# Reordering of the third unit's products, sums and combinations across the tensor, vector, scalar and GpSimd streams, with small moves in the second and general units

A Trainium2 kernel in raw Bass, reviewed for correctness before it was run.

## The reference

~~~python
import numpy as np
import jax
import jax.numpy as jnp
def _softmax(x, axis=-1):
    return jax.nn.softmax(x, axis=axis)
def _gelu(x):
    return jax.nn.gelu(x, approximate=True)
def _silu(x):
    return jax.nn.silu(x)
def _sigmoid(x):
    return jax.nn.sigmoid(x)
def _layernorm(x, axis=-1, eps=1e-05):
    m = jnp.mean(x, axis=axis, keepdims=True)
    v = jnp.var(x, axis=axis, keepdims=True)
    return (x - m) / jnp.sqrt(v + eps)
def _scatter_add(tgt, idx, src, axis=0):
    return tgt.at[idx].add(src)
def _segment_sum(src, seg, n):
    return jax.ops.segment_sum(src, seg, n)
kernel_name = 'mk_cond_resid_d2_seqx_r4_571936'
def setup_inputs(seed: int=0):
    np.random.seed(seed)
    _w = jnp.asarray
    def _rec_inputs():
        import jax
        import jax.numpy as jnp
        _rk = jax.random.key(seed)
        x = 7.22e-05 + 1 * jax.random.normal(jax.random.fold_in(_rk, 1), (8, 256, 1024), jnp.float32)
        _lenS = 256 - jax.random.randint(jax.random.fold_in(_rk, 7), (8,), 0, max(1, 256 // 4) + 1, jnp.int32)
        _lenS2 = 256 - jax.random.randint(jax.random.fold_in(_rk, 8), (8,), 0, max(1, 256 // 4) + 1, jnp.int32)
        itok_B_2_6 = jax.random.randint(jax.random.fold_in(_rk, 11), (8,), 2, 7, jnp.int32)
        itok_B_1_7 = jax.random.randint(jax.random.fold_in(_rk, 12), (8,), 1, 8, jnp.int32)
        return (x, itok_B_2_6, itok_B_1_7)
    x, itok_B_2_6, itok_B_1_7 = _rec_inputs()
    def _L0_cond_setup():
        import jax, jax.numpy as jnp
        import numpy as np
        B, N, H, F = (4, 128, 1024, 2752)
        L, R, RANK = (1, 16, 16)
        SCALE = 0.5
        key = jax.random.key(seed)
        ks = jax.random.split(key, 12)
        nrm = lambda k, shape, fan: jax.random.normal(k, shape, jnp.float32) * fan ** (-0.5)
        inp = {'x': jax.random.normal(ks[0], (B, N, H), jnp.float32), 'W_gate': nrm(ks[1], (F, H), H), 'W_up': nrm(ks[2], (F, H), H), 'W_down': nrm(ks[3], (H, F), F), 'A_gate': nrm(ks[4], (L, R, RANK, H), H), 'B_gate': nrm(ks[5], (L, R, F, RANK), RANK), 'A_up': nrm(ks[6], (L, R, RANK, H), H), 'B_up': nrm(ks[7], (L, R, F, RANK), RANK), 'A_down': nrm(ks[8], (L, R, RANK, F), F), 'B_down': nrm(ks[9], (L, R, H, RANK), RANK), 'lora_indices': jax.random.randint(ks[10], (B,), 0, R), 'layer_idx': 0}
        return inp
    _L0_cond_all = _L0_cond_setup()
    _L0_cond_in = {k: v for k, v in _L0_cond_all.items() if k in ('W_gate', 'W_up', 'W_down', 'A_gate', 'B_gate', 'A_up', 'B_up', 'A_down', 'B_down')}
    del _L0_cond_all
    def _L1_cond_setup():
        import jax, jax.numpy as jnp
        import numpy as np
        B, S, D_IN, D_OUT = (4, 512, 1024, 1024)
        N_ADAPTERS, MAX_RANK = (8, 16)
        key = jax.random.key(seed)
        ks = jax.random.split(key, 7)
        x = jax.random.normal(ks[0], (B, S, D_IN), dtype=jnp.float32)
        weight = jax.random.normal(ks[1], (D_OUT, D_IN), dtype=jnp.float32) * (1.0 / np.sqrt(D_IN))
        bias = jax.random.normal(ks[2], (D_OUT,), dtype=jnp.float32) * 0.01
        lora_a_weights = jax.random.normal(ks[3], (N_ADAPTERS, MAX_RANK, D_IN), dtype=jnp.float32) * (1.0 / np.sqrt(D_IN))
        lora_b_weights = jax.random.normal(ks[4], (N_ADAPTERS, D_OUT, MAX_RANK), dtype=jnp.float32) * 0.02
        scaling_factors = jax.random.uniform(ks[5], (N_ADAPTERS,), dtype=jnp.float32, minval=0.5, maxval=2.0)
        adapter_id = jax.random.randint(ks[6], (B,), 0, N_ADAPTERS, dtype=jnp.int64)
        return {'x': x, 'weight': weight, 'bias': bias, 'lora_a_weights': lora_a_weights, 'lora_b_weights': lora_b_weights, 'scaling_factors': scaling_factors, 'adapter_id': adapter_id}
    _L1_cond_all = _L1_cond_setup()
    _L1_cond_in = {k: v for k, v in _L1_cond_all.items() if k in ('weight', 'bias', 'lora_a_weights', 'lora_b_weights', 'scaling_factors')}
    del _L1_cond_all
    return {'x': x, 'itok_B_2_6': itok_B_2_6, 'itok_B_1_7': itok_B_1_7, 'L0_cond_W_gate': _L0_cond_in['W_gate'], 'L0_cond_W_up': _L0_cond_in['W_up'], 'L0_cond_W_down': _L0_cond_in['W_down'], 'L0_cond_A_gate': _L0_cond_in['A_gate'], 'L0_cond_B_gate': _L0_cond_in['B_gate'], 'L0_cond_A_up': _L0_cond_in['A_up'], 'L0_cond_B_up': _L0_cond_in['B_up'], 'L0_cond_A_down': _L0_cond_in['A_down'], 'L0_cond_B_down': _L0_cond_in['B_down'], 'L1_cond_weight': _L1_cond_in['weight'], 'L1_cond_bias': _L1_cond_in['bias'], 'L1_cond_lora_a_weights': _L1_cond_in['lora_a_weights'], 'L1_cond_lora_b_weights': _L1_cond_in['lora_b_weights'], 'L1_cond_scaling_factors': _L1_cond_in['scaling_factors']}
def reference(x, itok_B_2_6, itok_B_1_7, L0_cond_W_gate, L0_cond_W_up, L0_cond_W_down, L0_cond_A_gate, L0_cond_B_gate, L0_cond_A_up, L0_cond_B_up, L0_cond_A_down, L0_cond_B_down, L1_cond_weight, L1_cond_bias, L1_cond_lora_a_weights, L1_cond_lora_b_weights, L1_cond_scaling_factors):
    import jax
    import jax.numpy as jnp
    def _L0_cond_ref(x, W_gate, W_up, W_down, A_gate, B_gate, A_up, B_up, A_down, B_down, lora_indices, layer_idx):
        import jax, jax.numpy as jnp
        import numpy as np
        B, N, H, F = (4, 128, 1024, 2752)
        L, R, RANK = (1, 16, 16)
        SCALE = 0.5
        def lora_add(base, inp, A, B):
            Ab = A[layer_idx][lora_indices]
            Bb = B[layer_idx][lora_indices]
            t = jnp.einsum('bri,bni->bnr', Ab, inp)
            return base + jnp.einsum('bor,bnr->bno', Bb, t) * SCALE
        gate = lora_add(jnp.einsum('bnh,fh->bnf', x, W_gate), x, A_gate, B_gate)
        up = lora_add(jnp.einsum('bnh,fh->bnf', x, W_up), x, A_up, B_up)
        act = jax.nn.silu(gate) * up
        down = lora_add(jnp.einsum('bnf,hf->bnh', act, W_down), act, A_down, B_down)
        return down
    def _L1_cond_ref(x, weight, bias, lora_a_weights, lora_b_weights, scaling_factors, adapter_id):
        import jax, jax.numpy as jnp
        import numpy as np
        B, S, D_IN, D_OUT = (4, 512, 1024, 1024)
        N_ADAPTERS, MAX_RANK = (8, 16)
        base = jnp.einsum('bsi,oi->bso', x, weight) + bias
        a_sel = lora_a_weights[adapter_id]
        b_sel = lora_b_weights[adapter_id]
        scale = scaling_factors[adapter_id]
        low = jnp.einsum('bsi,bri->bsr', x, a_sel)
        delta = jnp.einsum('bsr,bor->bso', low, b_sel)
        return base + scale[:, None, None] * delta
    x = x + _L0_cond_ref(x, L0_cond_W_gate, L0_cond_W_up, L0_cond_W_down, L0_cond_A_gate, L0_cond_B_gate, L0_cond_A_up, L0_cond_B_up, L0_cond_A_down, L0_cond_B_down, itok_B_2_6, 0)
    x = x + _L1_cond_ref(x, L1_cond_weight, L1_cond_bias, L1_cond_lora_a_weights, L1_cond_lora_b_weights, L1_cond_scaling_factors, itok_B_1_7)
    return x
_drawn_inputs = setup_inputs
def setup_inputs(seed=0):
    import zlib
    import numpy as np
    out = dict(_drawn_inputs(seed))
    spreads = {}
    factors = {'L1_cond_bias': 8.0, 'L1_cond_scaling_factors': 2.951}
    for name, (base, spread) in spreads.items():
        noise = np.random.default_rng([zlib.crc32(name.encode()), seed]).standard_normal(out[name].shape)
        drawn = base * np.exp(spread * noise) if base else spread * noise
        out[name] = jnp.asarray(drawn.astype(out[name].dtype))
    for name, factor in factors.items():
        out[name] = (out[name] * factor).astype(out[name].dtype)
    return out
~~~

## The kernel before

This version passed the check below.

Parts that the change does not touch are left out, as marked.

~~~python
from contextlib import ExitStack
import concourse.bass as bass
from concourse import mybir
F32 = mybir.dt.float32
F32R = mybir.dt.float32r
ACT = mybir.ActivationFunctionType
ALU = mybir.AluOpType
P = 128
Q = 32
NQ = P // Q
KT = 8
KP = KT // 2
TT = 512
T = 1024
HALVES = 2
RAW = 3
RING = 4
USES = {"P1": ["A11"], "P2": ["A12"], "P3": ["S4"], "P4": ["A22"], "P5": ["S1"], "P6": ["S2"], "P7": ["S3"],
        "N": ["N"], "C": ["S"], "D": [], "A0": [], "A1": [], "E11": [], "E21": [], "E12": [], "E22": [],
        "c1": ["A11"], "c": ["A12"], "d1": ["A21"], "d": ["A22"]}
MOVES = {"P1": "B11", "P2": "B21", "P3": "B22", "P4": "T4", "P5": "T1", "P6": "T2", "P7": "T3"}
PLAIN = 2
REGIONS = ["B11", "B21", "T2", "B22", "T1", "T3", "T4"]
def build(nc, x, l0_index, l1_index, w_gate, w_up, w_down, a_gate, b_gate, a_up, b_up, a_down, b_down,
          w_out, bias_in, a_out, b_out, scale_in, out):
    NB, NS, H = x.shape
    F = w_gate.shape[0]
    R = a_gate.shape[2]
    HQ = H // NQ
    FB = 256
    FULL = F // P
    UNITS = FULL + 1
    ALL = HALVES * UNITS
    HC = P // 2
    BLOCKS = 11
# ... lines 36 to 38 left out
    act_d = nc.dram_tensor("act_scratch", [UNITS, P, HALVES * T], F32, kind="Internal").ap()
    xt_d = nc.dram_tensor("xt_scratch", [KT, P, HALVES * T], F32, kind="Internal").ap()
    with ExitStack() as ctx:
        def sem(name):
            return ctx.enter_context(nc.semaphore(name))
        base = -(-nc.sbuf_base // 64) * 64
        ctx.enter_context(nc.sbuf_tensor("arena", [P, 212832 // 4], F32))
        def at(name, offset, shape, dtype=F32):
            return nc.alloc_sbuf_tensor_at(name, shape, dtype, offset=base + offset)
        XR = {r: at(f"X_{r}", 16384 * i, [P, 2, KP, TT], F32R) for i, r in enumerate(REGIONS)}
# ... lines 49 to 52 left out
        TG = at("TG", 151552, [P, KT, P])
        TU = at("TU", 155648, [P, KT, P])
# ... lines 55 to 60 left out
        AG = [at(f"AG{p}", 172032 + 4096 * (1 - p), [P, KT, 2, 2, Q], F32R) for p in range(2)]
# ... lines 62 to 65 left out
        TM_HI = (slice(0, 2 * Q), slice(2 * Q, 4 * Q))
        TM_LO = (slice(2 * Q, 3 * Q), slice(0, Q))
        TM_AGAIN = (slice(3 * Q, 4 * Q), slice(Q, 2 * Q))
        BF_HI = ((1, 2, 3), (0, 2, 3))
# ... lines 70 to 72 left out
        ACT_HOMES = [65536, 81920, 131072]
# ... lines 74 to 102 left out
        ps = [ctx.enter_context(nc.psum_tensor(f"ps{j}", [P, T], F32)) for j in range(4)]
# ... lines 104 to 124 left out
                self.sem = sem(name)
                self.names = list(names)
                self.value = {n: i + 1 for i, n in enumerate(self.names)}
                assert len(self.value) == len(self.names)
                self.so_far = 0
            def up(self, name):
                assert self.names[self.so_far] == name, (self.names[self.so_far], name)
                self.so_far += 1
                return self.sem
            def after(self, name):
                return self.value[name]
        def full(U):
            return U // UNITS * FULL + min(U % UNITS + 1, FULL) if U >= 0 else 0
        def half_tile(U):
            return U % UNITS == FULL
        def plain(U):
            return U % UNITS < PLAIN
        def seven(U):
            return U // UNITS * (FULL - PLAIN) + min(max(U % UNITS + 1 - PLAIN, 0), FULL - PLAIN) if U >= 0 else 0
        def seven_half(U):
            return U // UNITS * (UNITS - PLAIN) + max(U % UNITS + 1 - PLAIN, 0) if U >= 0 else 0
        def seven_before(U):
            V = U - 1
            while V >= 0 and (plain(V) or half_tile(V)):
                V -= 1
            return V
        def summed_before(U):
            V = U - 1
            while V >= 0 and plain(V):
                V -= 1
            return V
        def stages_of(u):
            if u == 0:
                return ["c1", "c", "d1", "d", "A0", "A1"]
            if u < PLAIN:
                return ["first", "E11", "E21", "c1", "c", "E12", "d1", "d", "E22"]
            if u == PLAIN:
                return ["P1", "P6", "P5", "P2", "D", "P3", "P7", "P4"]
            if u == FULL:
                return ["P1", "N", "P2", "C"]
            return ["P1", "P6", "P5", "P7", "P2", "D", "P4", "P3"]
        def c11_stage(U):
            return (U, "E11" if plain(U) else "P2")
        def last_stage(U):
            return (U, "E22" if plain(U) else stages_of(U % UNITS)[-1])
        STAGES = []
        for U in range(ALL):
            for s in stages_of(U % UNITS):
                STAGES += [(U - 1, e) for e in ("E11", "E21", "E12", "E22")] if s == "first" else [(U, s)]
        pe_a = Order("pe_a", STAGES)
        ITEMS = [(U, item, s) for U, s in STAGES for item in USES[s]]
        w_at = {(U, item): n for n, (U, item, _) in enumerate(ITEMS)}
        w_hi, w_lo = sem("w_hi"), sem("w_lo")
        first_full = {"G": sem("first_gate"), "U": sem("first_up")}
        x_first_full = {n: sem(f"x_first_full{n}") for n in (2, 4, 6)}
        raw_full = [sem(f"raw_full{j}") for j in range(RAW)]
        tg_full, tu_full = sem("tg_full"), sem("tu_full")
        s_ready = [sem(f"s{j + 1}_ready") for j in range(4)]
        ag_turned, b_turned, bf_hi, bf_lo = (sem(n) for n in ("ag_turned", "b_turned", "bf_hi", "bf_lo"))
        ag_hi, ag_lo = sem("ag_hi"), sem("ag_lo")
        p1_done, silu1_done, silu2_done = (sem(n) for n in ("p1_done", "silu1_done", "silu2_done"))
        q_done, v_done, c22_done, c22d_done, c21_done, c12_done, act1_done, act2_done = (sem(n) for n in (
            "q_done", "v_done", "c22_done", "c22d_done", "c21_done", "c12_done", "act1_done", "act2_done"))
        act_stored = [sem(f"act_stored{c}") for c in range(2)]
        t_kept, t_hi, t_lo, mask_set = (sem(n) for n in ("t_kept", "t_hi", "t_lo", "mask_set"))
        indices_loaded, bias_loaded, scale_loaded, zeros_set, pick_set, pick_ready = (sem(n) for n in (
            "indices_loaded", "bias_loaded", "scale_loaded", "zeros_set", "pick_set", "pick_ready"))
        spilled = sem("spilled")
        SPILL_UNITS = [3, 4, 5, 6, 9, 10, 11, 12]
        def raw_order():
            order = [("x", 0, 0), ("x", 0, 1), ("Ag", 0, 0)]
            for U in range(ALL):
                h, u = divmod(U, UNITS)
                if u == 0:
                    if h == 1:
# ... lines 200 to 239 left out
        RAW_ORDER = raw_order()
# ... lines 241 to 249 left out
        LATER = [("B11", 1), ("B21", 1), ("B12", 1), ("B22", 1), ("T1", 0), ("T2", 0), ("T1", 1), ("T2", 1),
# ... lines 251 to 265 left out
        B_OPEN, B_CLOSE = [], []
# ... lines 267 to 282 left out
        T_ORDER = [i for i in RAW_ORDER if i[0] in ("D", "Bd", "Al", "Wo")]
        t_at = {item: n for n, item in enumerate(T_ORDER)}
        MADE = [i for i in T_ORDER if i not in (("Al",), ("Wo", 1))]
# ... lines 286 to 292 left out
        ACT_TILES = UNITS - 1
        PIECES = [(0, 0), (1, 0), (0, 1), (1, 1)] + [(t, pr) for t in range(2, ACT_TILES) for pr in range(2)]
# ... lines 295 to 309 left out
        C_PAIRS = [2, 0] + [(3, 2, 1, 0)[m % 4] for m in range(2 * KT - 2)]
        A_PAIRS = [3, 1]
# ... lines 312 to 393 left out
        def _(eng):
            V = nc.vector
# ... lines 396 to 402 left out
            def turn_tile(item):
# ... lines 404 to 409 left out
                if kind == "G":
                    if U > 0:
                        wait_w_low(eng, U - 1, "A12")
                        if seven_half(U - 1):
                            eng.wait_ge(s_ready[1], seven_half(U - 1))
                            eng.wait_ge(s_ready[3], seven(U - 1))
                            eng.wait_ge(s_ready[2], seven(U - 1))
                    dst, done = TG, tg_full
                else:
                    if U > 0:
                        wait_w_low(eng, U - 2 if half_tile(U - 1) else U - 1, "A22")
                        if seven(U - 1):
                            eng.wait_ge(s_ready[2], seven(U - 1))
# ... lines 423 to 427 left out
            def s_home_free(U, i):
                if U % UNITS == PLAIN:
                    wait_stage(eng, U - PLAIN, "A1" if i < 3 else "A0")
                V_ = summed_before(U) if i < 3 else seven_before(U)
                if V_ >= 0:
                    name = {1: "S", 2: "N"}[i] if half_tile(V_) else f"S{i}"
                    wait_w_low(eng, V_, name)
            def sums(U, which):
                a11, a12 = parts(TG)
                a21, a22 = parts(TU)
                s1, s2, s3, s4 = (s[:, :, :] for s in s_sum)
                for i in which:
                    s_home_free(U, i)
                    if i == 1:
                        eng.wait_ge(tg_full, U + 1)
                        eng.wait_ge(tu_full, full(U))
                        if seven_half(U - 1):
                            eng.wait_ge(s_ready[1], seven_half(U - 1))
                        V.tensor_tensor(s1, a21, a22, ALU.add).then_inc(s_ready[0], 1)
                    elif i == 2:
                        if seven(U - 1):
                            eng.wait_ge(s_ready[3], seven(U - 1))
                        eng.wait_ge(s_ready[0], seven_half(U))
                        V.tensor_tensor(s2, s1, a11, ALU.subtract).then_inc(s_ready[1], 1)
                    elif i == 3:
                        V.tensor_tensor(s3, a11, a21, ALU.subtract).then_inc(s_ready[2], 1)
                    else:
                        eng.wait_ge(s_ready[1], seven_half(U))
                        V.tensor_tensor(s4, a12, s2, ALU.subtract).then_inc(s_ready[3], 1)
            def sums_half_tile(U):
                a11, a12 = parts(TG)
                eng.wait_ge(tg_full, U + 1)
                s_home_free(U, 1)
                eng.wait_ge(s_ready[1], seven_half(U - 1))
                V.tensor_tensor(s_sum[0][:, :, :], a11, a12, ALU.add).then_inc(s_ready[0], 1)
                s_home_free(U, 2)
                eng.wait_ge(s_ready[3], seven(U - 1))
                V.tensor_scalar(s_sum[1][:, :, :], a11, -1.0, None, ALU.mult).then_inc(s_ready[1], 1)
            def turn_x(item):
# ... lines 467 to 479 left out
                elif h == 1 and n == 4:
                    wait_stage(eng, FULL - 1, "P4")
                dst = xt[n // 4 if kind == "x" else 0]
                V.transpose(dst[:, :, n % 4 * 256:(n % 4 + 1) * 256].rearrange("p k (t i) -> p k t i", i=Q),
# ... lines 484 to 540 left out
            def add_q(U):
                eng.wait_ge(p1_done, seven_half(U))
                eng.wait_ge(act2_done, U)
                wait_stage(eng, U, "P6")
                V.tensor_tensor(qbuf[:, :], p1buf[:, :], bank(U % 2, "b"), ALU.add).then_inc(q_done, 1)
            def add_v(U):
                wait_stage(eng, U, "P7")
                eng.wait_ge(act_stored[1], 16 * U)
                V.tensor_tensor(vbuf[:, :], p1buf[:, :], bank(U % 2, "b"), ALU.add).then_inc(v_done, 1)
                eng.wait_ge(v_done, seven_half(U))
                V.tensor_tensor(vbuf[:, :], vbuf[:, :], bank(U % 2, "c"), ALU.add).then_inc(c22_done, 1)
            def add_v_third(U):
                wait_stage(eng, U, "P5")
                eng.wait_ge(act_stored[1], 16 * U)
                eng.wait_ge(q_done, seven_half(U))
                V.tensor_tensor(vbuf[:, :], qbuf[:, :], bank(U % 2, "c"), ALU.add).then_inc(v_done, 1)
            def add_c22_third(U):
                wait_stage(eng, U, "P7")
                eng.wait_ge(v_done, seven_half(U))
                V.tensor_tensor(vbuf[:, :], vbuf[:, :], bank(U % 2, "b"), ALU.add).then_inc(c22_done, 1)
            def add_c22(U):
                wait_stage(eng, U, "D")
                eng.wait_ge(c22_done, seven(U))
                V.tensor_tensor(vbuf[:, :], vbuf[:, :], bank(U % 2, "d"), ALU.add).then_inc(c22d_done, 1)
            def first_act(U):
                wait_stage(eng, U, "P4")
                eng.wait_ge(act_stored[0], 16 * U)
                before = qbuf if U % UNITS == PLAIN else p1buf
# ... lines 569 to 571 left out
                V.tensor_tensor(c21buf[:, :], c21buf[:, :], s1buf[:, :], ALU.mult).then_inc(act1_done, 1)
            def add_c12(U):
                wait_stage(eng, U, "P3")
                eng.wait_ge(q_done, seven_half(U))
                V.tensor_tensor(qbuf[:, :], qbuf[:, :], bank(U % 2, "c"), ALU.add).then_inc(c12_done, 1)
            def second_act(U):
                rows = slice(0, HC if half_tile(U) else P)
                eng.wait_ge(silu2_done, U + 1)
                if half_tile(U):
                    eng.wait_ge(v_done, seven_half(U))
                else:
                    eng.wait_ge(c22d_done, seven(U))
# ... lines 584 to 599 left out
            def half_tile_second(U):
                c = bank(U % 2, "c")
                wait_stage(eng, U, "C")
                eng.wait_ge(p1_done, seven_half(U))
                eng.wait_ge(act2_done, U)
                V.tensor_tensor(qbuf[0:HC, :], p1buf[0:HC, :], c[0:HC, :], ALU.add).then_inc(q_done, 1)
                eng.wait_ge(act_stored[1], 16 * U)
                V.tensor_tensor(vbuf[0:HC, :], p1buf[HC:P, :], c[HC:P, :], ALU.add).then_inc(v_done, 1)
# ... lines 608 to 610 left out
                    turn_x(("x", 0, 4))
                    turn_x(("x", 0, 5))
                    turn_ag(("Ag", 0, 0))
                else:
                    second_act(U - 1)
                x_low(h, "B11", 1)
                turn_x(("x", h, 6))
                turn_x(("x", h, 7))
                x_low(h, "B12", 1)
                turn_ag(("Ag", h, 1))
                turn_tile(("G", U + 1))
                x_sum(h, "T1", 0)
                x_sum(h, "T2", 0)
                turn_b(("b", h, 0))
                turn_tile(("U", U + 1))
                x_low(h, "T1", 0)
                x_sum(h, "T1", 1)
                x_low(h, "T2", 0)
                for p in range(2):
                    for w in range(2):
                        t_low(h, p, w)
                x_low(h, "T1", 1)
                x_sum(h, "T2", 1)
            def second_unit(U):
                h = U // UNITS
                turn_tile(("G", U + 1))
                turn_tile(("U", U + 1))
                sums(U + 1, (1, 2))
                x_low(h, "T2", 1)
                plain_act1(U - 1)
                plain_act2(U - 1)
                x_sum(h, "T3", 0)
                x_sum(h, "T3", 1)
                turn_b(("b", h, 1))
                plain_act1(U)
                x_sum(h, "T4", 0)
                x_sum(h, "T4", 1)
                sums(U + 1, (4,))
                plain_act2(U)
                x_low(h, "T3", 0)
            def third_unit(U):
                h = U // UNITS
                add_q(U)
                x_low(h, "T3", 1)
                sums(U, (3,))
                add_v_third(U)
                x_low(h, "T4", 0)
                x_low(h, "T4", 1)
                turn_tile(("G", U + 1))
                turn_tile(("U", U + 1))
                sums(U + 1, (1, 2))
                add_c22_third(U)
                add_c22(U)
                sums(U + 1, (3, 4))
                first_act(U)
                add_c12(U)
            def unit(U):
                h, u = divmod(U, UNITS)
                if not plain(U - 1):
                    second_act(U - 1)
                add_q(U)
                turn_tile(("G", U + 1))
                if u + 1 < FULL:
                    turn_tile(("U", U + 1))
                if u % 2:
                    turn_b(("b", h, (u + 1) // 2))
                if u + 1 < FULL:
                    sums(U + 1, (1, 2, 3))
                else:
                    sums_half_tile(U + 1)
                if u in SPILL_UNITS:
                    turn_x(("y", h, SPILL_UNITS.index(u)))
                add_v(U)
                if u + 1 < FULL:
                    sums(U + 1, (4,))
                add_c22(U)
                first_act(U)
                if h == 0 and u in (18, 19):
                    for j in range(2):
                        turn_x(("x", 1, 2 * (u - 18) + j))
                if h == 0 and u == FULL - 1:
                    turn_tile(("G", U + 2))
                if h == 1 and u == FULL - 1:
                    turn_item(("D", 0, 0))
                add_c12(U)
                if h == 0 and u == FULL - 1:
                    turn_x(("x", 1, 4))
                    turn_x(("x", 1, 5))
            def last_unit(U):
                h = U // UNITS
                second_act(U - 1)
                if h == 0:
                    turn_tile(("U", U + 1))
                    x_low(1, "B12", 0)
                    x_low(1, "B11", 0)
                    x_low(1, "B21", 0)
                    turn_ag(("Ag", 1, 0))
                    half_tile_first(U)
                else:
                    turn_item(("D", 0, 1))
                    half_tile_first(U)
                    turn_ad(0)
                half_tile_second(U)
            def turn_item(item):
                n = t_at[item]
                src = take(item)
                dst = turned[n % 2]
                if n == 0:
                    wait_w_low(eng, ALL - 2, "A22")
                    eng.wait_ge(s_ready[2], seven(ALL - 1))
                elif n == 1:
                    wait_w_low(eng, ALL - 1, "A12")
                    for i in range(2):
                        eng.wait_ge(s_ready[i], seven_half(ALL - 1))
                    eng.wait_ge(s_ready[3], seven(ALL - 1))
                else:
# ... lines 727 to 979 left out
        def _(sp):
# ... lines 981 to 1006 left out
            def load_tile(item, w):
                U = item[1]
# ... lines 1009 to 1099 left out
            def load_acc(pr, k):
                wait_stage(sp, ALL - 1, ("P1" if k < 4 else "P2") if pr == 0 else "C")
                sp.dma_start(acc[pr][:, k, :], xt_d[k, :, pr * T:(pr + 1) * T]).then_inc(acc_loaded[pr][k], 16)
            for item in RAW_ORDER:
# ... lines 1104 to 1160 left out
        def _(eng):
            A = nc.scalar
# ... lines 1163 to 1171 left out
            def w_high(U, item):
# ... lines 1173 to 1178 left out
                if item in ("A11", "A12"):
                    eng.wait_ge(tg_full, U + 1)
                elif item in ("A21", "A22"):
                    eng.wait_ge(tu_full, full(U))
                elif item in ("S", "S1", "N", "S2"):
                    eng.wait_ge(s_ready["SN".index(item) if len(item) == 1 else int(item[1]) - 1], seven_half(U))
                else:
                    eng.wait_ge(s_ready[int(item[1]) - 1], seven(U))
                src, hi, _ = w_places(U, item)
                A.activation(hi, src, ACT.Copy).then_inc(w_hi, 1)
            def ag_high(h, p):
                eng.wait_ge(ag_turned, 2 * h + p + 1)
                if h == 1:
                    for item in (("S3", "S4") if p == 0 else ("N", "S")):
                        wait_w_low(eng, FULL - 1 if p == 0 else FULL, item)
                A.activation(AG[p][:, :, :, 0, :], ts[:, :].rearrange("p (k w r) -> p k w r", k=KT, w=2), ACT.Copy
                             ).then_inc(ag_hi, 1)
            X_READY = {"B11": 1, "B21": 1, "B12": 3, "B22": 3}
            X_FREE = {"B11": (FULL, "P1"), "B21": (FULL, "P2"), "T2": (FULL, "C"), "B22": (FULL, "C"),
                      "T1": (FULL - 1, "P5"), "B12": (FULL - 1, "P7"), "T4": (FULL - 1, "P4")}
            def x_high(h, name, kq):
                if name == "T3":
# ... lines 1201 to 1212 left out
            def copy_p1(U):
                wait_stage(eng, U, "P1")
                if U % UNITS == PLAIN:
                    eng.wait_ge(t_lo, U // UNITS * 4 + 4)
# ... lines 1217 to 1224 left out
            def silu_second(U):
                rows = slice(0, HC if half_tile(U) else P)
                if half_tile(U):
                    eng.wait_ge(q_done, seven_half(U))
                else:
                    eng.wait_ge(c12_done, seven(U))
# ... lines 1231 to 1281 left out
                                 ).then_inc(t_hi, 1)
            def first_unit(U):
                h = U // UNITS
                if h == 1:
                    x_high(h, "B22", 0)
                    silu_second(U - 1)
                x_high(h, "B11", 1)
                ag_high(h, 0)
                x_high(h, "B21", 1)
                if h == 1:
                    store_act(U - 1)
                x_high(h, "B12", 1)
                x_high(h, "B22", 1)
                ag_high(h, 1)
                w_high(U + 1, "A11")
                w_high(U + 1, "A12")
                x_high(h, "T1", 0)
                x_high(h, "T2", 0)
                w_high(U + 1, "A21")
                w_high(U + 1, "A22")
                b_high(U)
                x_high(h, "T1", 1)
                for p in range(2):
                    t_keep(h, p)
                for p in range(2):
                    t_high(h, p)
                b_high(U + 1)
            def second_unit(U):
                h = U // UNITS
                silu_first(U - 1)
                silu_plain(U - 1)
                x_high(h, "T2", 1)
                w_high(U + 1, "A11")
                silu_first(U)
                store_act(U - 1)
                w_high(U + 1, "S2")
                silu_plain(U)
                b_high(U + 1)
                w_high(U + 1, "S1")
                x_high(h, "T3", 0)
                x_high(h, "T3", 1)
                w_high(U + 1, "A12")
            def third_unit(U):
                h = U // UNITS
                copy_p1(U)
                w_high(U, "S4")
                store_act(U - 1)
                x_high(h, "T4", 0)
                x_high(h, "T4", 1)
                w_high(U, "S3")
                w_high(U, "A22")
                silu_first(U)
                w_high(U + 1, "A11")
                b_high(U + 1)
                w_high(U + 1, "S2")
                w_high(U + 1, "S1")
                w_high(U + 1, "S3")
            def unit(U):
                h, u = divmod(U, UNITS)
                if not plain(U - 1):
                    silu_second(U - 1)
                copy_p1(U)
                w_high(U, "A12")
                store_act(U - 1)
                w_high(U, "A22")
                w_high(U, "S4")
                if u == FULL - 1:
                    if h == 1:
                        act_high(0, 0)
                w_high(U + 1, "A11")
                b_high(U + 1)
                if u == FULL - 1:
                    if h == 0:
                        x_high(1, "B12", 0)
                    else:
                        act_high(1, 0)
                if u < FULL - 1:
                    w_high(U + 1, "S2")
                    silu_first(U)
                    w_high(U + 1, "S1")
                    w_high(U + 1, "S3")
                else:
                    silu_first(U)
                    w_high(U + 1, "N")
                    w_high(U + 1, "A12")
                    if h == 1:
                        item_high(("D", 0, 0))
# ... lines 1369 to 1371 left out
            def last_unit(U):
# ... lines 1373 to 1384 left out
                if h == 0:
                    w_high(U + 1, "A12")
                    x_high(1, "B21", 0)
                    w_high(U + 1, "A21")
                    w_high(U + 1, "A22")
                else:
                    ad_high(0)
                    act_high(0, 1)
            def act_high(t, pr):
                cols = slice(pr * T, (pr + 1) * T)
                eng.wait_ge(stage_loaded[t % 2], 16 * (t // 2 + 1))
                if t == 0:
                    wait_stage(eng, ALL - 2, "P5")
                elif t == 1:
                    wait_stage(eng, ALL - 2, "P7")
                elif t == 2:
                    wait_stage(eng, ALL - 1, "C")
# ... lines 1402 to 1411 left out
            def item_high(item):
                eng.wait_ge(it_turned, t_at[item] + 1)
                if item[0] == "D":
                    bb = item[1]
                    if bb == 0:
                        wait_stage(eng, ALL - 2, "P4")
                    elif bb == 1:
                        wait_w_low(eng, ALL - 1, "S")
                        eng.wait_ge(v_done, seven_half(ALL - 1))
                        eng.wait_ge(act2_done, ALL)
                        for c in range(2):
# ... lines 1423 to 1500 left out
            w_high(0, "A21")
            w_high(0, "A22")
            ag_rows(eng, raw[n % RAW], raw_full[n % RAW], 1, first_rows)
            x_high(0, "B12", 0)
# ... lines 1505 to 1578 left out
        def _(eng):
            G = nc.gpsimd
# ... lines 1581 to 1597 left out
                assert n == made[0]
                made[0] += 1
                eng.wait_ge(w_hi, n + 1)
                src, hi, low = w_places(U, item)
                G.tensor_tensor(low, src, hi.bitcast(F32), ALU.subtract).then_inc(w_lo, 1)
            def x_low(h, name, kq):
                eng.wait_ge(x_hi.sem, x_hi.after((h, name, kq)))
                G.tensor_tensor(x_home(name, kq, 1), x_source(name, kq), x_home(name, kq, 0).bitcast(F32),
                                ALU.subtract).then_inc(x_lo_p.up((h, name, kq)), 1)
            def ag_low(h, p):
                eng.wait_ge(ag_hi, 2 * h + p + 1)
                G.tensor_tensor(AG[p][:, :, :, 1, :], ts[:, :].rearrange("p (k w r) -> p k w r", k=KT, w=2),
                                AG[p][:, :, :, 0, :].bitcast(F32), ALU.subtract).then_inc(ag_lo, 1)
            def first_unit(U):
                h = U // UNITS
                if h == 0:
                    for item in ("A11", "A12", "A21", "A22"):
                        w_low(U, item)
                else:
                    w_low(U, "A21")
                    w_low(U, "A22")
                x_low(h, "B22", 0)
                ag_low(h, 0)
                x_low(h, "B21", 1)
                x_low(h, "B22", 1)
                ag_low(h, 1)
                for item in ("A11", "A12", "A21", "A22"):
                    w_low(U + 1, item)
                b_low(U)
                b_low(U + 1)
            def second_unit(U):
                w_low(U + 1, "A11")
                w_low(U + 1, "S2")
                w_low(U + 1, "S1")
                b_low(U + 1)
                w_low(U + 1, "A12")
            def third_unit(U):
                for item in ("S4", "S3", "A22"):
                    w_low(U, item)
                w_low(U + 1, "A11")
                b_low(U + 1)
                for item in ("S2", "S1", "S3"):
                    w_low(U + 1, item)
            def b_low(U):
                u = U % UNITS
                eng.wait_ge(bf_hi, U + 1)
                eng.wait_ge(w_lo, made[0])
                for w in range(2):
                    rows = slice(w * Q, (w + 1) * Q)
                    src, dst = b_places(u, w, rows, rows)
                    last = G.tensor_tensor(dst, src, b_rounded(u, rows).bitcast(F32), ALU.subtract)
                last.then_inc(bf_lo, 1)
                eng.wait_ge(bf_lo, U + 1)
            def act_low(t, pr):
                cols = slice(pr * T, (pr + 1) * T)
                eng.wait_ge(act_hi.sem, act_hi.after((t, pr)))
                G.tensor_tensor(acts[t % 3][:, 1, cols], stage[t % 2][:, cols],
                                acts[t % 3][:, 0, cols].bitcast(F32), ALU.subtract
                                ).then_inc(act_lo.up((t, pr)), 1)
            def item_low(item):
                for g in range(2):
                    eng.wait_ge(it_hi.sem, it_hi.after((item, g)))
                    src, hi, low = item_places(item, g)
                    last = G.tensor_tensor(low, src, hi.bitcast(F32), ALU.subtract)
                last.then_inc(it_lo.up(item), 1)
            def ad_low(bb):
                eng.wait_ge(ad_hi, bb + 1)
                G.tensor_tensor(Ad[bb % 2][:, :, :, 1, :], Ad_turned[:, :, :, :],
                                Ad[bb % 2][:, :, :, 0, :].bitcast(F32), ALU.subtract).then_inc(ad_lo, 1)
            def x1_low(pr, k):
                eng.wait_ge(x1_hi, pr * KT + k + 1)
                G.tensor_tensor(X1lo[pr][:, k, :], acc[pr][:, k, :],
                                X1hi[pr][k // 4][:, k % 4, :].bitcast(F32), ALU.subtract).then_inc(x1_lo_p, 1)
            for U in range(ALL):
                h, u = divmod(U, UNITS)
# ... lines 1673 to 1678 left out
                elif u < FULL - 1:
                    for item in ("A12", "A22", "S4"):
                        w_low(U, item)
                    w_low(U + 1, "A11")
                    b_low(U + 1)
                    for item in ("S2", "S1", "S3"):
                        w_low(U + 1, item)
                elif u == FULL - 1:
                    for item in ("A12", "A22", "S4"):
                        w_low(U, item)
                    w_low(U + 1, "A11")
# ... lines 1690 to 1722 left out
        def _(eng):
            def matmul(dst, stationary, moving, start=False, stop=False):
                return nc.tensor.matmul(dst, stationary, moving, start=start, stop=stop, skip_group_check=True)
            THREE = ((0, 0), (0, 1), (1, 0))
# ... lines 1727 to 1734 left out
            def adapter(U, w, p, dst, start=False):
# ... lines 1736 to 1738 left out
                return matmul(dst, Bf[U % 2][:, w, p, :], Tm[w][:, p * TT:(p + 1) * TT], start=start, stop=True)
            def stage_p(U, name, dst, start=True):
                item = USES[name][0]
                wait_w_low(eng, U, item)
# ... lines 1743 to 1756 left out
            def free_c(U):
                at_least(c12_done, seven(U - 2))
                at_least(v_done, seven_half(U - 2))
                at_least(silu2_done, U - 1)
                if U % UNITS == 1:
# ... lines 1762 to 1767 left out
            def a_product(U, p, kq):
                h = U // UNITS
                dst = bank(1, "dc"[p])
                if kq == 0:
                    at_least(c22d_done, seven(U - 1))
                    at_least(v_done, seven_half(U - 1))
                    eng.wait_ge(ag_lo, 2 * h + p + 1)
                for k in range(4 * kq, 4 * kq + 4):
# ... lines 1776 to 1834 left out
                up(U, "E11", adapter(U, 0, 0, a))
                up(U, "E21", adapter(U, 1, 0, b))
                up(U, "E12", adapter(U, 0, 1, c))
                up(U, "E22", adapter(U, 1, 1, d))
            def chunk1(U, dst, row):
                for e in range(2):
                    item = f"A{row}{e + 1}"
                    wait_w_low(eng, U, item)
                    product(U, item, f"B{e + 1}1", dst, start=(e == 0), stop=False)
            def second_unit(U):
                a, b, c, d = (bank(U % 2, n) for n in "abcd")
                free_a(U)
                chunk1(U, a, 1)
                free_b(U)
                chunk1(U, b, 2)
                first_adapters(U - 1)
                up(U, "E11", adapter(U, 0, 0, a))
                up(U, "E21", adapter(U, 1, 0, b))
                free_c(U)
                chunk2(U, "c", c, 1, range(KP), True)
                up(U, "E12", adapter(U, 0, 1, c))
                free_d(U)
                chunk2(U, "d", d, 2, range(KP), True)
                up(U, "E22", adapter(U, 1, 1, d))
            def third_unit(U):
                a, b, c, d = (bank(U % 2, n) for n in "abcd")
                free_a(U)
                up(U, "P1", stage_p(U, "P1", a))
                free_b(U)
                up(U, "P6", stage_p(U, "P6", b))
                free_c(U)
                up(U, "P5", stage_p(U, "P5", c))
                eng.wait_ge(p1_done, seven_half(U))
                stage_p(U, "P2", a, start=False)
                up(U, "P2", adapter(U, 0, 0, a))
                free_d(U)
                up(U, "D", adapter(U, 1, 1, d, start=True))
                eng.wait_ge(v_done, seven_half(U))
                stage_p(U, "P3", c, start=False)
                up(U, "P3", adapter(U, 0, 1, c))
                eng.wait_ge(q_done, seven_half(U))
                up(U, "P7", stage_p(U, "P7", b))
                eng.wait_ge(c22_done, seven(U))
                stage_p(U, "P4", b, start=False)
                up(U, "P4", adapter(U, 1, 0, b))
            def unit(U):
                a, b, c, d = (bank(U % 2, n) for n in "abcd")
                free_a(U)
                up(U, "P1", stage_p(U, "P1", a))
                free_b(U)
                up(U, "P6", stage_p(U, "P6", b))
                free_c(U)
                up(U, "P5", stage_p(U, "P5", c))
                eng.wait_ge(q_done, seven_half(U))
                up(U, "P7", stage_p(U, "P7", b, start=False))
                eng.wait_ge(p1_done, seven_half(U))
                stage_p(U, "P2", a, start=False)
                up(U, "P2", adapter(U, 0, 0, a))
                free_d(U)
                up(U, "D", adapter(U, 1, 1, d, start=True))
                eng.wait_ge(v_done, seven_half(U))
                stage_p(U, "P4", b, start=False)
                up(U, "P4", adapter(U, 1, 0, b))
                eng.wait_ge(c22_done, seven(U))
                stage_p(U, "P3", c, start=False)
                up(U, "P3", adapter(U, 0, 1, c))
            def last_unit(U):
                a, b, c, d = (bank(U % 2, n) for n in "abcd")
                free_a(U)
                up(U, "P1", stage_p(U, "P1", a))
                free_c(U)
                wait_w_low(eng, U, "N")
                up(U, "N", product(U, "N", "T2", c))
                eng.wait_ge(p1_done, seven_half(U))
                stage_p(U, "P2", a, start=False)
                adapter(U, 0, 0, a)
                up(U, "P2", adapter(U, 1, 0, a))
                wait_w_low(eng, U, "S")
                product(U, "S", "B22", c, start=False)
# ... lines 1914 to 1917 left out
            def open_pair(s):
# ... lines 1919 to 1928 left out
                else:
                    eng.wait_ge(v_done, seven_half(ALL - 1))
                return ps[pair_of[s]]
            def tiles_there(bb, pr):
# ... lines 1933 to 2092 left out
_INS = ["x", "itok_B_2_6", "itok_B_1_7", "L0_cond_W_gate", "L0_cond_W_up", "L0_cond_W_down",
# ... lines 2094 to 2096 left out
_OUTS = [((8, 256, 1024), "float32")]
def kernel(**inputs):
# ... lines 2099 to 2104 left out
    for name in _INS:
        a = _np.ascontiguousarray(inputs[name])
        arrays[f"in_{name}_dram"] = a
        args.append(nc.dram_tensor(f"in_{name}_dram", a.shape, _mybir.dt.from_np(a.dtype), kind="ExternalInput").ap())
    for i, (shape, dtype) in enumerate(_OUTS):
        dt = _mybir.dt.from_np(_np.dtype(dtype))
        args.append(nc.dram_tensor(f"out_{i}_dram", shape, dt, kind="ExternalOutput").ap())
# ... lines 2112 to 2115 left out
~~~

## The change

In the third unit of each half (the first to use seven products), P7 now runs before P3, so `C22` can be finished and its PSUM input released earlier. S3 is therefore built in the second unit and S4 in the third, and the scalar and GpSimd split streams follow the new item order. The vector stream moves `add_c22_third`, `add_c22` and `add_c12` ahead of work for the next unit, so it waits less and the tensor engine is fed sooner. In general units `add_v` runs before the spill transpose, which releases P4 earlier.

~~~diff
--- before.py
+++ after.py
@@ -158,9 +158,9 @@
                 return ["c1", "c", "d1", "d", "A0", "A1"]
             if u < PLAIN:
                 return ["first", "E11", "E21", "c1", "c", "E12", "d1", "d", "E22"]
             if u == PLAIN:
-                return ["P1", "P6", "P5", "P2", "D", "P3", "P7", "P4"]
+                return ["P1", "P6", "P5", "P2", "D", "P7", "P3", "P4"]
             if u == FULL:
                 return ["P1", "N", "P2", "C"]
             return ["P1", "P6", "P5", "P7", "P2", "D", "P4", "P3"]
         def c11_stage(U):
@@ -644,27 +644,27 @@
                 turn_b(("b", h, 1))
                 plain_act1(U)
                 x_sum(h, "T4", 0)
                 x_sum(h, "T4", 1)
-                sums(U + 1, (4,))
+                sums(U + 1, (3,))
                 plain_act2(U)
                 x_low(h, "T3", 0)
             def third_unit(U):
                 h = U // UNITS
                 add_q(U)
                 x_low(h, "T3", 1)
-                sums(U, (3,))
+                sums(U, (4,))
                 add_v_third(U)
                 x_low(h, "T4", 0)
                 x_low(h, "T4", 1)
+                add_c22_third(U)
+                add_c22(U)
                 turn_tile(("G", U + 1))
                 turn_tile(("U", U + 1))
                 sums(U + 1, (1, 2))
-                add_c22_third(U)
-                add_c22(U)
+                add_c12(U)
                 sums(U + 1, (3, 4))
                 first_act(U)
-                add_c12(U)
             def unit(U):
                 h, u = divmod(U, UNITS)
                 if not plain(U - 1):
                     second_act(U - 1)
@@ -677,11 +677,11 @@
                 if u + 1 < FULL:
                     sums(U + 1, (1, 2, 3))
                 else:
                     sums_half_tile(U + 1)
+                add_v(U)
                 if u in SPILL_UNITS:
                     turn_x(("y", h, SPILL_UNITS.index(u)))
-                add_v(U)
                 if u + 1 < FULL:
                     sums(U + 1, (4,))
                 add_c22(U)
                 first_act(U)
@@ -1315,21 +1315,21 @@
                 silu_first(U)
                 store_act(U - 1)
                 w_high(U + 1, "S2")
                 silu_plain(U)
+                w_high(U + 1, "S1")
                 b_high(U + 1)
-                w_high(U + 1, "S1")
                 x_high(h, "T3", 0)
                 x_high(h, "T3", 1)
                 w_high(U + 1, "A12")
             def third_unit(U):
                 h = U // UNITS
                 copy_p1(U)
-                w_high(U, "S4")
+                w_high(U, "S3")
                 store_act(U - 1)
                 x_high(h, "T4", 0)
                 x_high(h, "T4", 1)
-                w_high(U, "S3")
+                w_high(U, "S4")
                 w_high(U, "A22")
                 silu_first(U)
                 w_high(U + 1, "A11")
                 b_high(U + 1)
@@ -1631,9 +1631,9 @@
                 w_low(U + 1, "S1")
                 b_low(U + 1)
                 w_low(U + 1, "A12")
             def third_unit(U):
-                for item in ("S4", "S3", "A22"):
+                for item in ("S3", "S4", "A22"):
                     w_low(U, item)
                 w_low(U + 1, "A11")
                 b_low(U + 1)
                 for item in ("S2", "S1", "S3"):
@@ -1868,13 +1868,13 @@
                 stage_p(U, "P2", a, start=False)
                 up(U, "P2", adapter(U, 0, 0, a))
                 free_d(U)
                 up(U, "D", adapter(U, 1, 1, d, start=True))
+                eng.wait_ge(q_done, seven_half(U))
+                up(U, "P7", stage_p(U, "P7", b))
                 eng.wait_ge(v_done, seven_half(U))
                 stage_p(U, "P3", c, start=False)
                 up(U, "P3", adapter(U, 0, 1, c))
-                eng.wait_ge(q_done, seven_half(U))
-                up(U, "P7", stage_p(U, "P7", b))
                 eng.wait_ge(c22_done, seven(U))
                 stage_p(U, "P4", b, start=False)
                 up(U, "P4", adapter(U, 1, 0, b))
             def unit(U):
~~~

## The check

The check is the build for the chip, then a run in the instruction-level simulator with its race detector on. The run must end, and the outputs must be finite and agree with the reference within bounds. The ways it can end:

A. it passes
B. a data race: two accesses to the same memory (SBUF, PSUM or DRAM) that nothing orders, a PSUM bank conflict among them
C. a semaphore race: a wait that different increments can meet, or an increment or clear that is not ordered with a wait and can change what the wait sees
D. deadlock or hang: instructions wait on each other for ever, whether the build finds the cycle, the simulator stops, or the run times out
E. NaN or inf turns up in an output or on the way
F. wrong values: finite, but they differ from the reference by more than the check allows
G. a read of memory that was never written or still holds another tile's data, or an access out of bounds
H. the build refuses the kernel: no space, an operand or instruction that the hardware rules do not allow, or a check of the builder such as low-precision accumulation
I. the chip stops the program with an error

## The review, before the run

**Stage and item order.** For u = 2 the stages are now P1, P6, P5, P2, D, P7, P3, P4. `third_unit` on the tensor engine calls `up` in exactly that order. `ITEMS` becomes A11, S2, S1, A12, S3, S4, A22. The scalar and GpSimd streams both issue A11, S2, S1, A12 in `second_unit` and S3, S4, A22 in `third_unit`. `assert n == made[0]` therefore holds on GpSimd.

**Sums.** S3 for U+1 follows `sums(U + 1, (1, 2))`, which already waited on `tg_full` and `tu_full`. Its home waits for stage A0, as S4's does. S4 waits on `s_ready[1]`. Before TG is overwritten, `turn_tile` waits for both `s_ready[2]` and `s_ready[3]` to reach `seven(U-1)`. Safe.

**PSUM.** P7 restarts bank b only after `q_done`, so `add_q` has read P6. P3 adds to c after `v_done`, and P4 adds to b after `c22_done`. Each matches the vector instruction that read the bank. Safe.

**Deadlock.** At U = 2, `add_c22_third` needs P7, which needs S3, T3 and `q_done`; all come earlier. `turn_tile(("U", 3))` needs the low part of A22, which follows S4, made right after `add_q`. `add_c12` needs P3, which needs `v_done` and S4. `first_act` needs P4, which needs `c22_done`, A22 and T4. No cycle found.

**General unit.** `add_v` needs P7 and the earlier store of vbuf. Moving it before `turn_x(("y", ...))` leaves the order of raw takes unchanged. The swap of `b_high` and S1 matches the GpSimd order.

**qbuf in the third unit.** This place deserves the least trust. `add_q` sets qbuf = P1 + P6. `add_c12` updates it in place: `V.tensor_tensor(qbuf[:, :], qbuf[:, :], bank(U % 2, "c"), ALU.add).then_inc(c12_done, 1)`. `first_act` has `before = qbuf if U % UNITS == PLAIN else p1buf`. In this unit P7 restarts bank b, so b holds only P7 + P4 + adapter and P1 + P6 must come from qbuf.

The old order ran `first_act` and then `add_c12`. The new order runs `add_c12(U)`, `sums(U + 1, (3, 4))`, `first_act(U)`. `first_act` now reads a qbuf that `add_c12` has rewritten.

Nothing on the vector queue waits for that write. The waits in between are the low parts of S3 and S4 of U, and `s_ready[1]` for S2 of U+1, issued before `add_c12`. `first_act` then waits on P4 and `act_stored[0]`. P4 follows `c22_done` and `v_done`, both from before `add_c12`. The waiters on `c12_done` in view are `silu_second(U)`, which runs in the next unit, and `free_c` two units later. The hidden lines of `first_act` cannot wait for this unit's `c12_done`: the old order would then have hung.

The Trainium skill's VectorE page says that same-engine program order does not make a read after a write safe without a semaphore, although one intervening operation removed the stale read when measured. This code orders same-engine pairs by semaphore even at a distance. `add_c22` waits on `c22_done`, and S2 waits on `s_ready[3]` before overwriting what the previous S4 read. A detector that counts only semaphore order will therefore report the qbuf pair at U = 2.

If the detector accepted queue order, the numbers would still be wrong. C21 would be P1 + P6 + P5 + P3 + P7 + P4 plus both adapters. The up projection would then carry P5 + P3 and a gate adapter in one quadrant of unit 2 of each half. That is finite but far off. A wait on `c12_done` would remove the race and keep the wrong sum. The cure is to restore `first_act` before `add_c12`, or to keep P1 + P6 in a separate buffer.

Shapes, dtypes and allocations are unchanged.

Chances: A 2%, B 71%, C 1%, D 3%, E 0.5%, F 21%, G 0.5%, H 0.5%, I 0.5%.

Forecast: B.

## The result

The version failed with a data race.

~~~text
RaceCondition: Single-core race (core 0)
READ(qbuf_79) without proper synchronization with prior op WRITE(qbuf_79) which is DVE instruction #62, but this READ is only synchronized with DVE instructions through #61.
Prior Instruction I-310 : DVE TensorTensor wait:S[q_done]>=1 out=[dt.float32@qbuf_79_set:[[512, 128], [1, 512]]] in=[dt.float32@qbuf_79_set:[[512, 128], [1, 512]], dt.float32@ps1_set:[[1024, 128], [1, 512]]] op=AluOpType.add  update:S[c12_done]++1
Current Instruction I-318 : DVE TensorTensor wait:S[act_stored0]>=32 out=[dt.float32@c21buf_81_set:[[512, 128], [1, 512]]] in=[dt.float32@qbuf_79_set:[[512, 128], [1, 512]], dt.float32@ps0_set+512:[[1024, 128], [1, 512]]] op=AluOpType.add  update:S[c21_done]++1
~~~

## The repair

A later version passed the same check. Against the failing version:

~~~diff
--- before.py
+++ after.py
@@ -655,21 +655,21 @@
                 sums(U, (4,))
                 add_v_third(U)
                 x_low(h, "T4", 0)
                 x_low(h, "T4", 1)
                 add_c22_third(U)
                 add_c22(U)
                 turn_tile(("G", U + 1))
                 turn_tile(("U", U + 1))
                 sums(U + 1, (1, 2))
-                add_c12(U)
                 sums(U + 1, (3, 4))
                 first_act(U)
+                add_c12(U)
             def unit(U):
                 h, u = divmod(U, UNITS)
                 if not plain(U - 1):
                     second_act(U - 1)
                 add_q(U)
                 turn_tile(("G", U + 1))
                 if u + 1 < FULL:
                     turn_tile(("U", U + 1))
                 if u % 2:
~~~

## Why

**The fault.** In the third unit, `qbuf` holds P1 + P6 once `add_q` has run. Besides `add_v_third`, which still runs ahead of both, two later instructions read that sum.

- `add_c12` reads it and overwrites it in place: `V.tensor_tensor(qbuf[:, :], qbuf[:, :], bank(U % 2, "c"), ALU.add).then_inc(c12_done, 1)`.
- `first_act` reads it through `before = qbuf if U % UNITS == PLAIN else p1buf`.

The version that passed ran `first_act(U)` and then `add_c12(U)`. The change ran `add_c12(U)`, `sums(U + 1, (3, 4))`, `first_act(U)`. A write that had followed the last read of the old sum now precedes it.

**The message.** The reader waits `S[act_stored0]>=32`. The code has `eng.wait_ge(act_stored[0], 16 * U)`, so U = 2, which is the `PLAIN` unit of the first half. The writer waits `S[q_done]>=1`, and `seven_half(2)` is 2 + 1 − 2 = 1.

The writer's operands are `qbuf` and `ps1`, with its result in `qbuf`; that is `add_c12`. The reader adds `qbuf` to `ps0` at 512 and writes `c21buf`; that is the first add of `first_act`.

The writer raises `c12_done`, and nothing between the two instructions waits on it. The read is ordered only through DVE instruction #61. In the changed order, the vector operation just before `add_c12` is S2 of U + 1. S4 of U + 1 waits for it with `eng.wait_ge(s_ready[1], seven_half(U))`, called with U + 1. That fits a bound of #61 with the write at #62, though the message does not name #61.

The wait on P4 does not help. P4 needs `v_done` and `c22_done`, both raised before `add_c12`.

**Beneath the race.** The order is also wrong arithmetically. P7 restarts bank b with `stage_p(U, "P7", b)`, so P1 + P6 reaches C21 only through `qbuf`. After `add_c12`, `qbuf` also contains P5, P3 and an adapter term. C21 would then be P1 + P6 + P5 + P3 + P7 + P4 plus two adapter terms. The detector stopped the program first, so no run shows these values.

**The repair.** It moves the one line `add_c12(U)` back behind `first_act(U)` and changes nothing else. `first_act` again reads the P1 + P6 written by `add_q`. The in-place update comes after the last reader of the old sum. This cures both the race and the sum. A wait on `c12_done` before the read would only silence the race and leave the sum wrong (not run).

The rest of the change survives in the version that passed:

- P7 ahead of P3;
- S3 and S4 exchanged, across units in the vector stream and within the third unit in the scalar and GpSimd streams;
- `add_c22_third` and `add_c22` ahead of the next tile's work;
- `add_v` ahead of the spill transpose;
- S1 ahead of `b_high`.

None of these has anything to do with the fault.

**Not settled.** The same code runs again in the `PLAIN` unit of the second half, at U = 24. The run ended before it, so a second report there is inferred from the code.

## On a chip

Yes, by the code: two vector operations, S3 and S4 of the next unit, lie between the write and the read, so the read would most likely see the updated `qbuf` and C21 would be finite but wrong. The Trainium skill's page "VectorE: DVE Perf Modes" reports stale reads for consecutive unsynchronised operations and none with one operation between, so a stale read, which here would happen to give the right sum, is unlikely. Not run on a chip.

## The review in hindsight

The review was right in the letter, the buffer and the pair of instructions. The deciding step was to ask which value `before = qbuf if U % UNITS == PLAIN else p1buf` expects, and then to see that "`first_act` now reads a qbuf that `add_c12` has rewritten."

It then listed each wait between the write and the read and found that none covers the write. It also closed the one escape, a wait inside `first_act`, by arguing that the earlier order would have hung on it. That took the argument from a suspicion to a forecast.

It separated the race from the wrong sum as well, and said that a wait on `c12_done` would cure only the first. The repair restores the order, as the review proposed. No real flaw shows in its reasoning.

## What to carry to other kernels

When a line that updates a buffer in place is moved, list every reader of the old value and check that each still comes before the update. A semaphore added for the new order can satisfy a race detector and still deliver the wrong value. Look for operands chosen by a condition: here only the `PLAIN` unit reads `qbuf` in `first_act`, while other units take `p1buf`. Vector instructions on one queue that touch the same bytes are not synchronised for such a detector unless a wait or an explicit drain covers the producer.
